# A change to a kernel

A Trainium2 kernel in raw Bass. Each change is traced through the code before it is run; then its result is given, and at the end why.

## The inputs

From the reference program:

~~~python
kernel_name = 'mk_gnn_preln_d2_gnn_r8_a943b3'
~~~

The reference program's inputs, by name, type and shape:

~~~text
x: float32 [1250, 512]
src: int32 [20000]
dst: int32 [20000]
edge_attr_64: float32 [20000, 64]
L0_gnn_W1: float32 [1088, 512]
L0_gnn_b1: float32 [512]
L0_gnn_W2: float32 [512, 512]
L0_gnn_b2: float32 [512]
L0_gnn_W3: float32 [1024, 512]
L0_gnn_b3: float32 [512]
L0_gnn_W4: float32 [512, 512]
L0_gnn_b4: float32 [512]
L0_gnn_gamma: float32 [512]
L0_gnn_beta: float32 [512]
L1_gnn_W_self: float32 [512, 512]
L1_gnn_W_neigh: float32 [512, 512]
L1_gnn_bias: float32 [512]
L1_gnn_gamma: float32 [512]
L1_gnn_beta: float32 [512]
~~~

## The kernel

This version passes the check below. Parts that the changes do not touch are left out, as marked.

~~~python
from contextlib import ExitStack
import numpy as np
import concourse.bass as bass
from concourse import mybir
F32 = mybir.dt.float32
F32R = mybir.dt.float32r
I32 = mybir.dt.int32
BF16 = mybir.dt.bfloat16
ALU = mybir.AluOpType
ACT = mybir.ActivationFunctionType
AX = mybir.AxisListType
P = 128
D = 512
C = D // P
DE = 64
N_NODES = 1250
N_EDGES = 20000
NT = -(-N_NODES // P)
NP = NT * P
NG = NT // 2
# ... lines 21 to 23 left out
PAIRS = ET // 2
QUADS = -(-ET // 4)
LAST_QUAD = ET - 4 * (QUADS - 1)
GW = 2 * P
# ... lines 28 to 35 left out
def build(nc, x, src_t, dst_t, dst_r, ea_t, ident_d, iota_d, w, v, out):
    assert NT % 2 == 0 and PAIRS % 2 == 1 and PAIRS >= 7 and QUADS % 2 == 0
    def scratch(name, shape, dt=F32):
        return nc.dram_tensor(name, shape, dt, kind="Internal").ap()
    tab_a = scratch("tab_a", [NP, D])
    tab_b = scratch("tab_b", [NP, D])
    tab_h = scratch("tab_h", [NP, D])
    tab_h2 = scratch("tab_h2", [NP, D])
# ... lines 44 to 46 left out
    with ctx:
        top = [-(-nc.sbuf_base // 64) * 64]
        def sb(name, shape, dt=F32):
            size = int(np.prod(shape[1:])) * (2 if dt == BF16 else 4)
            t = nc.alloc_sbuf_tensor_at(name, shape, dt, offset=top[0])
            top[0] += -(-size // 64) * 64
            assert top[0] <= nc.sbuf_usable_end, (name, top[0])
            return t
        def sem(name):
# ... lines 56 to 61 stand in the diff
        aggT = sb("aggT", [P, C + 1, NP])
        keep = sb("keep", [P, NG, 4 * GW])
        vec = {k: sb(f"vec_{k}", [P, D]) for k in ("b4", "gamma0", "beta0", "bias1", "gamma1", "beta1")}
        b3col = sb("b3col", [P, C])
        b2rows = sb("b2rows", [P, D], F32R)
        ones_r = sb("ones_r", [P, P], F32R)
        ones_b = sb("ones_b", [P, P], BF16)
        ident = sb("ident", [P, P])
        iota = sb("iota", [P, P])
        windows = sb("windows", [P, NT])
# ... lines 72 to 78 left out
        phase = top[0]
        w1c_raw = sb("w1c_raw", [P, D])
# ... lines 81 to 96 left out
        top[0] = phase
        ga = [sb(f"ga{q}", [P, 2, D]) for q in range(2)]
        gb = [sb(f"gb{q}", [P, 2, D]) for q in range(2)]
        idx_ab = [sb(f"idx_ab{q}", [P, 4], I32) for q in range(2)]
        r1 = sb("r1", [P, 2, D])
        r2 = [sb(f"r2{q}", [P, 2, D]) for q in range(2)]
        h1f = sb("h1f", [P, 2, D])
        h1_hi = [sb(f"h1_hi{q}", [P, C, GW], F32R) for q in range(2)]
        h1_lo = [sb(f"h1_lo{q}", [P, C, GW], F32R) for q in range(2)]
        ea_raw = [sb(f"ea_raw{q}", [P, GW]) for q in range(2)]
        ea_st = [sb(f"ea_st{q}", [P, GW], F32R) for q in range(2)]
        onehot = [sb(f"onehot{j}", [P, P]) for j in range(4)]
        end1 = top[0]
        top[0] = phase
        x1 = sb("x1", [P, NT, D])
        g_hi = sb("g_hi", [P, C, GW], F32R)
        g_lo = sb("g_lo", [P, C, GW], F32R)
        z3 = sb("z3", [P, 2, D])
        r3 = sb("r3", [P, 2, D])
        u_hi = sb("u_hi", [P, C, GW], F32R)
        u_lo = sb("u_lo", [P, C, GW], F32R)
# ... lines 118 to 123 stand in the diff
        gr = [a[:, j, :] for a in (z3, r3) for j in range(2)]
        gr += [a[:].bitcast(F32).rearrange("p c e -> p (c e)")[:, j * D:(j + 1) * D]
               for a in (g_hi, g_lo) for j in range(2)]
# ... lines 127 to 132 stand in the diff
        s_xin = [sem(f"x_in{j}") for j in range(2)]
        s_tabh = [sem(f"h_stored{j}") for j in range(2)]
        s_taba = [sem(f"a_stored{j}") for j in range(2)]
        s_tabb = [sem(f"b_stored{j}") for j in range(2)]
# ... lines 137 to 144 left out
        s_out = [sem(f"out_stored{j}") for j in range(2)]
# ... lines 146 to 148 left out
        s_apart = sem("apart")
        s_b2 = sem("b2_steps")
        s_whi = sem("w_hi_ready")
        s_wlo = sem("w_lo_ready")
# ... lines 153 to 173 left out
        s_e1, s_c1, s_q1, s_l1, s_x1 = (sem(f"mish1_{k}") for k in ("exp", "cap", "square", "log", "quotient"))
# ... lines 175 to 178 left out
        s_e2, s_c2, s_q2, s_l2, s_x2 = (sem(f"mish2_{k}") for k in ("exp", "cap", "square", "log", "quotient"))
# ... lines 180 to 183 left out
        s_edge_done = sem("agg_complete")
        s_pe_edge = sem("pe_edges_done")
        s_ghi = sem("agg_hi")
        s_gs = sem("agg_split")
        s_z3p = sem("z3_in_psum")
        s_z3 = sem("z3_ready")
        s_e3, s_c3, s_q3, s_l3, s_x3 = (sem(f"mish3_{k}") for k in ("exp", "cap", "square", "log", "quotient"))
        s_u = sem("u_ready")
        s_uhi = sem("u_hi_ready")
        s_us = sem("u_split")
        s_o4 = sem("out4_in_psum")
        s_hb = sem("h_plus_b4")
        s_y = sem("y_ready")
        s_bn2 = sem("ln2_stats")
        s_mv2 = sem("ln2_moments")
        s_ln2 = sem("ln2_log")
        s_rstd2 = sem("ln2_rstd")
        s_t2 = sem("ln2_steps")
        s_xb = sem("x_plus_beta")
        s_x1r = sem("x1_ready")
        s_nmr2 = sem("ln3_shift")
        s_h2 = sem("h2_ready")
        s_h2T = sem("h2T_in_psum")
        s_h2hi = sem("h2T_hi")
        s_h2s = sem("h2T_split")
        s_qps = sem("q_in_psum")
        s_q = sem("q_ready")
        s_idx3 = sem("gather3_index")
        s_hot3 = sem("onehot3_ready")
        s_seg3 = sem("segment3_in_psum")
        s_agg3 = sem("segment3_added")
# ... lines 215 to 222 stand in the diff
        s_h4 = sem("h4_ready")
        s_xb4 = sem("x1_plus_beta")
        s_bn4 = sem("ln4_stats")
        s_mv4 = sem("ln4_moments")
        s_ln4 = sem("ln4_log")
        s_rstd4 = sem("ln4_rstd")
        s_t4 = sem("ln4_steps")
        s_res = sem("result_ready")
        block = ctx.enter_context(nc.Block())
        wk = {k: W_ORDER.index(k) for k in W_ORDER}
# ... lines 233 to 238 stand in the diff
                body(g)
        def apart(eng):
            eng.sem_inc(s_apart, 1)
        def three_pass(pe, o, a_hi, a_lo, b_hi, b_lo, first, last):
# ... lines 243 to 246 left out
        def _(sp):
            def load_w(k):
                if k >= 2:
                    sp.wait_ge(s_wlo, k - 1)
                sp.dma_start(w_raw[k % 2][:], w[W_ORDER[k]].rearrange("(c p) n -> p c n", p=P)
                             ).then_inc(s_wraw[k % 2], 16)
            sp.dma_start(ident[:], ident_d).then_inc(s_const, 16)
# ... lines 254 to 263 left out
            for k in vec:
                sp.dma_start(vec[k][:], v[k].partition_broadcast(P)).then_inc(s_const, 16)
# ... lines 266 to 275 left out
            def stores(g, last):
                for j in range(2):
                    n = 2 * g + j
                    sp.wait_ge(s_h, n + 1)
                    sp.dma_start(tab_h[bass.ds(n * P, P), :], hout[j][:]).then_inc(s_tabh[j], 16)
                    if not last:
                        sp.dma_start(xin[j][:], x[bass.ds((n + 2) * P, P), :]).then_inc(s_xin[j], 16)
                for j in range(2):
                    n = 2 * g + j
                    sp.wait_ge(s_aev, n + 1)
                    sp.dma_start(tab_a[bass.ds(n * P, P), :], a_sb[j][:]).then_inc(s_taba[j], 16)
                    sp.wait_ge(s_bev, n + 1)
                    sp.dma_start(tab_b[bass.ds(n * P, P), :], b_sb[j][:]).then_inc(s_tabb[j], 16)
# ... lines 289 to 297 left out
            def load_ea(m, c):
                p = 2 * m + c
                for half in range(2):
                    sp.dma_start(ea_raw[c % 2][half * DE:(half + 1) * DE, :],
                                 ea_t[:, bass.ds(p * GW, GW)]).then_inc(s_ea[c % 2], 16)
            sp.wait_ge(s_pev, NG)
            for j in range(2):
                sp.wait_ge(s_taba[j], 16 * NG)
                sp.wait_ge(s_tabb[j], 16 * NG)
                sp.wait_ge(s_tabh[j], 16 * NG)
# ... lines 308 to 318 left out
            sp.wait_ge(s_edge_done, 1)
            sp.wait_ge(s_pe_edge, 1)
            def rows_in(g):
                for j in range(2):
                    n = 2 * g + j
                    sp.dma_start(xt[j][:], x[bass.ds(n * P, P), :]).then_inc(s_ht2[j], 16)
                    sp.dma_start(ht[j][:], tab_h[bass.ds(n * P, P), :]).then_inc(s_ht2[j], 16)
            def h2_out(g):
                for j in range(2):
                    n = 2 * g + j
                    sp.wait_ge(s_h2, n + 1)
                    sp.dma_start(tab_h2[bass.ds(n * P, P), :], h2o[j][:]).then_inc(s_h2st[j], 16)
            rows_in(0)
            with sp.Fori(0, NG - 1) as g:
                h2_out(g)
                sp.wait_ge(s_x1r, 2 * g + 2)
                rows_in(g + 1)
            h2_out(NG - 1)
            with sp.Fori(0, NG) as g:
# ... lines 338 to 344 stand in the diff
        @block.gpsimd
        def _(pool):
            pool.memset(b2raw[:], 0.0).then_inc(s_b2clear, 1)
            pool.memset(ones_b[:], 1.0).then_inc(s_ones, 1)
            pool.memset(aggT[:], 0.0).then_inc(s_zero, 1)
            def split_w(k):
                slot = W_SLOT[W_ORDER[k]]
                pool.wait_ge(s_whi, k + 1)
                pool.tensor_tensor(w_lo[slot][:], w_raw[k % 2][:], w_hi[slot][:].bitcast(F32),
                                   ALU.subtract).then_inc(s_wlo, 1)
            for k in range(4):
                split_w(k)
            def gather(m, c):
                p = 2 * m + c
                q = c % 2
                pool.tensor_copy(idx_ab[q][:, 0:2], src_i[:, bass.ds(2 * p, 2)]).then_inc(s_idx, 1)
                pool.tensor_copy(idx_ab[q][:, 2:4], dst_i[:, bass.ds(2 * p, 2)]).then_inc(s_idx, 1)
                pool.wait_ge(s_idx, 2 * p + 2)
                apart(pool)
# ... lines 364 to 372 left out
            for j in range(2):
                pool.wait_ge(s_tabh[j], 16 * NG)
                pool.wait_ge(s_taba[j], 16 * NG)
                pool.wait_ge(s_tabb[j], 16 * NG)
            pool.wait_ge(s_pev, NG)
# ... lines 378 to 381 left out
            def h1_low(m, c):
                p = 2 * m + c
                pool.wait_ge(s_h1hi, p + 1)
                pool.tensor_tensor(h1_lo[c % 2][:], h1f[:].rearrange("p a b -> p (a b)").rearrange(
                    "p (c e) -> p c e", c=C), h1_hi[c % 2][:].bitcast(F32), ALU.subtract).then_inc(s_h1s, 1)
# ... lines 387 to 392 left out
            with pool.Fori(0, (PAIRS - 3) // 2) as m:
                step(m, 0)
                step(m, 1)
            step((PAIRS - 3) // 2, 0)
# ... lines 397 to 408 stand in the diff
                t = 4 * quad
                if not first:
                    pool.wait_ge(s_seg3, t - 4)
                pool.tensor_copy(idx_r[h][:, 0:count], src_i[:, bass.ds(t, count)]).then_inc(s_idx3, 1)
                for j in range(count):
                    if j == 0:
                        pool.wait_ge(s_idx3, quad + 1)
                        apart(pool)
                    pool.indirect_dma_start(
                        out=gr[4 * h + j], out_offset=None, in_=tab_h2,
                        in_offset=bass.IndirectOffsetOnAxis(ap=idx_r[h][:, j:j + 1], axis=0)).then_inc(s_gr[4 * h + j], 16)
            gather3(0, 0, first=True)
            gather3(1, 1, first=True)
            with pool.Fori(1, ET // 8) as k:
                for h in range(2):
# ... lines 424 to 433 stand in the diff
            def nodes0(g):
                for j in range(2):
                    n = 2 * g + j
                    act.wait_ge(s_mv, n + 1)
# ... lines 438 to 441 left out
                    since(act, s_tabh[j], 16 * g)
                    act.activation(hout[j][:], xin[j][:], ACT.Relu, bias=rs0[:, j, 2:3],
                                   scale=rs0[:, j, 1:2]).then_inc(s_h, 1)
                for j in range(2):
                    n = 2 * g + j
                    act.wait_ge(s_aps, n + 1)
                    since(act, s_taba[j], 16 * g)
                    act.activation(a_sb[j][:], psum[:, 2 + j, :], ACT.Copy).then_inc(s_aev, 1)
                act.wait_ge(s_pps, g + 1)
                for c in range(C):
                    ins = act.activation(keep[:, bass.ds(g, 1), c * GW:(c + 1) * GW].rearrange("p a d -> p (a d)"),
# ... lines 453 to 456 left out
            def e1(m, c):
                act.wait_ge(s_pre1, 2 * m + c + 1)
                act.activation(r1[:], psum[:, 0:2, :], ACT.Exp).then_inc(s_e1, 1)
# ... lines 460 to 468 left out
            def e2(m, c):
                act.wait_ge(s_pre2, 2 * (2 * m + c) + 2)
                q = c % 2
                act.activation(r2[q][:], psum[:, 2 + 2 * q:4 + 2 * q, :], ACT.Exp, scale=-1.0).then_inc(s_e2, 1)
# ... lines 473 to 496 left out
            with act.Fori(0, (PAIRS - 3) // 2) as m:
                step(m, 1)
                step(m, 2)
            mm = (PAIRS - 3) // 2
            step(mm, 1)
            for c in (1, 2):
                sq2(mm, c)
                ln2(mm, c)
# ... lines 505 to 516 stand in the diff
                act.activation(r3[:], r3[:], ACT.Square, bias=1.0).then_inc(s_q3, 1)
                act.wait_ge(s_q3, g + 1)
# ... lines 519 to 536 stand in the diff
            def split_w(k):
                slot = W_SLOT[W_ORDER[k]]
                dve.wait_ge(s_wraw[k % 2], 16 * (k // 2 + 1))
                dve.tensor_copy(w_hi[slot][:], w_raw[k % 2][:]).then_inc(s_whi, 1)
            N_CONST = 16 * (1 + 3 + 2 + 1 + len(vec) + C + 2 + 2)
            def ln0(g, j):
                n = 2 * g + j
                dve.wait_ge(s_xin[j], 16 * g + 16)
                apart(dve)
                dve.bn_stats(bn0[:, j, :], xin[j][:]).then_inc(s_bn, 1)
                dve.wait_ge(s_bn, n + 1)
                apart(dve)
                dve.bn_aggr(mv0[:, j, :], bn0[:, j, :]).then_inc(s_mv, 1)
                dve.wait_ge(s_rstd, n + 1)
                dve.wait_ge(s_mv, n + 1)
                dve.tensor_scalar(rs0[:, j, 2:3], mv0[:, j, 0:1], -1.0, rs0[:, j, 1:2],
                                  ALU.mult, ALU.mult).then_inc(s_nmr, 1)
            def node_group(g):
                for j in range(2):
                    ln0(g, j)
                for j in range(2):
# ... lines 558 to 560 left out
                    pt = psum[:, j, :].rearrange("p (c e) -> p c e", c=C)
                    dve.tensor_copy(hT_hi[:, :, j * P:(j + 1) * P], pt).then_inc(s_hThi, 1)
                    dve.wait_ge(s_hThi, n + 1)
                    dve.tensor_tensor(hT_lo[:, :, j * P:(j + 1) * P], pt,
                                      hT_hi[:, :, j * P:(j + 1) * P].bitcast(F32), ALU.subtract).then_inc(s_hT, 1)
                for j in range(2):
# ... lines 567 to 569 left out
                    dve.tensor_tensor(b_sb[j][:], psum[:, 4 + j, :], b1b[:], ALU.add).then_inc(s_bev, 1)
# ... lines 571 to 579 left out
            dve.tensor_tensor(dr_span[:], dr_max[:], dr_min[:], ALU.subtract).then_inc(s_ix, 1)
            dve.tensor_copy(w1c_hi[:], w1c_raw[:]).then_inc(s_b2, 1)
            dve.tensor_scalar(b2rows[:], b2raw[:], -1.0, None, ALU.mult).then_inc(s_b2, 1)
            dve.wait_ge(s_b2, 2)
            dve.tensor_tensor(w1c_lo[:], w1c_raw[:], w1c_hi[:].bitcast(F32), ALU.subtract).then_inc(s_b2, 1)
            dve.scalar_tensor_tensor(b2rows[32:64, :], b2raw[32:64, :], -1.0, b2rows[32:64, :].bitcast(F32),
                                     ALU.mult, ALU.subtract).then_inc(s_b2, 1)
# ... lines 587 to 593 left out
            for j in range(4):
                of_quad = [a[:].rearrange("p (q b) -> p q b", b=4)[:, :, j] for a in (dst_rel, dst_f)]
                dve.tensor_tensor(of_quad[0], of_quad[1], base_b[:], ALU.subtract).then_inc(s_ix, 1)
            dve.wait_ge(s_ix, 11)
            dve.wait_ge(s_pps, NG)
            def ea_split(m, c):
# ... lines 600 to 604 left out
                dve.tensor_tensor(ea_st[q][DE:P, :], ea_raw[q][DE:P, :], ea_st[q][DE:P, :].bitcast(F32),
                                  ALU.subtract).then_inc(s_east, 1)
            def ab_sum(m, c):
# ... lines 608 to 611 left out
                dve.tensor_tensor(ga[q][:], ga[q][:], gb[q][:], ALU.add).then_inc(s_ab, 1)
# ... lines 613 to 618 left out
            def tail1(m, c):
# ... lines 620 to 622 left out
                for b in range(2):
                    dve.scalar_tensor_tensor(h1f[:, b, :], r1[:, b, :], 1.0, psum[:, b, :],
                                             ALU.subtract, ALU.mult).then_inc(s_h1, 1)
# ... lines 626 to 632 left out
            def tail2(m, c):
                q = c % 2
                dve.wait_ge(s_x2, 2 * m + c + 1)
                for j in range(2):
                    dve.scalar_tensor_tensor(r2[q][:, j, :], r2[q][:, j, :], 1.0, psum[:, 2 + 2 * q + j, :],
                                             ALU.subtract, ALU.mult).then_inc(s_msg, 1)
            def edges(sorted_tiles):
                def hots(m, c):
                    p = 2 * m + c
                    for j in range(2):
                        dve.tensor_scalar(onehot[2 * (c % 2) + j][:], iota[:, 0:P],
                                          dst_rel[:, bass.ds(2 * p + j, 1)], None, ALU.is_equal).then_inc(s_hot, 1)
                def add(m, c):
# ... lines 646 to 650 left out
                    dve.tensor_tensor(dst, dst, psum[:, 6 + c % 2, :].rearrange("p (c e) -> p c e", c=C),
                                      ALU.add).then_inc(s_agg, 1)
                def every_window(m, c):
                    p = 2 * m + c
                    for j in range(2):
                        t = 2 * p + j
                        with dve.Fori(0, NT // 2) as k:
                            for b in range(2):
                                nth = t * NT + 2 * k + b
                                dve.wait_ge(s_agg, nth + 1)
                                dve.tensor_scalar(onehot[b][:], iota[:], windows[:, bass.ds(2 * k + b, 1)],
                                                  dst_f[:, bass.ds(t, 1)], ALU.add, ALU.is_equal).then_inc(s_hot, 1)
                                dve.wait_ge(s_seg, nth + 1)
                                dst = aggT[:, 0:C, bass.ds((2 * k + b) * P, P)]
                                dve.tensor_tensor(dst, dst, psum[:, 6 + b, :].rearrange("p (c e) -> p c e", c=C),
                                                  ALU.add).then_inc(s_agg, 1)
# ... lines 667 to 684 left out
                if not sorted_tiles:
                    dve.sem_inc(s_agg, 1)
# ... lines 687 to 694 left out
                mm = (PAIRS - 5) // 2
# ... lines 696 to 700 left out
                if sorted_tiles:
                    hots(mm, 4)
                add_up(mm, 3)
                add_up(mm, 4)
                dve.wait_ge(s_agg, PAIRS if sorted_tiles else ET * NT + 1)
# ... lines 706 to 715 left out
            with dve.If(widest < P):
                edges(True)
            with dve.Else():
                edges(False)
# ... lines 720 to 793 stand in the diff
                    "p (c e) -> p c e", c=C + 1)
            def hot(t, j):
                for one in (one3, count3):
                    ins = dve.tensor_scalar(one[j][:], iota[:], dst_rel[:, bass.ds(t, 1)], None, ALU.is_equal)
                ins.then_inc(s_hot3, 1)
            def neighbours(sorted_tiles):
                if sorted_tiles:
                    def add(quad, b, count=4, more=4):
                        for j in range(4):
# ... lines 803 to 805 left out
                            if j == 0:
                                base = dve.value_load(base_b[0:1, bass.ds(quad, 1)], min_val=0, max_val=LAST_BASE)
                        dve.wait_ge(s_seg3, 4 * quad + count)
                        dve.wait_ge(s_agg3, quad)
                        dst = aggT[:, :, bass.ds(base, P)]
                        dve.tensor_tensor(dst, dst, seg3(b), ALU.add).then_inc(s_agg3, 1)
                    for j in range(4):
                        hot(j, j)
                    for b in range(2):
                        add(b, b)
                    with dve.Fori(1, (QUADS - 2) // 2) as k:
                        for b in range(2):
                            add(2 * k + b, b)
                    add(QUADS - 2, 0, more=LAST_QUAD)
                    add(QUADS - 1, 1, count=LAST_QUAD, more=0)
                    dve.wait_ge(s_agg3, QUADS)
                else:
                    dve.sem_inc(s_agg3, 1)
                    with dve.Fori(0, ET) as t:
                        with dve.Fori(0, NT // 2) as k:
                            for b in range(2):
                                nth = t * NT + 2 * k + b
                                dve.wait_ge(s_agg3, nth + 1)
                                for one in (one3, count3):
# ... lines 830 to 836 stand in the diff
            with dve.If(widest < P):
# ... lines 838 to 881 stand in the diff
            def square(o, lhs_hi, lhs_lo, name, e0, first=True, last=True):
                slot = W_SLOT[name]
                for c in range(C):
                    cols = slice(e0, e0 + P)
                    mm = three_pass(pe, o, lhs_hi[:, c, cols], lhs_lo[:, c, cols], w_hi[slot][:, c, :],
                                    w_lo[slot][:, c, :], first and c == 0, last and c == C - 1)
                return mm
            def turned(bank, name, rhs_hi, rhs_lo):
                slot = W_SLOT[name]
                for f in range(C):
                    o = psum[:, bank + f // 2, (f % 2) * GW:(f % 2 + 1) * GW]
                    for c in range(C):
                        cols = slice(f * P, (f + 1) * P)
                        mm = three_pass(pe, o, w_hi[slot][:, c, cols], w_lo[slot][:, c, cols], rhs_hi[:, c, :],
                                        rhs_lo[:, c, :], c == 0, c == C - 1)
                return mm
            pe.wait_ge(s_const, 16 * (1 + 3 + 2 + 1 + len(vec) + C + 2 + 2))
            def nodes0(g):
# ... lines 900 to 906 left out
                for j in range(2):
                    n = 2 * g + j
                    pe.wait_ge(s_hT, n + 1)
                    pe.wait_ge(s_wlo, 1)
                    since(pe, s_aev, 2 * g)
                    square(psum[:, 2 + j, :], hT_hi, hT_lo, "W1a", j * P).then_inc(s_aps, 1)
                    pe.wait_ge(s_wlo, 2)
                    since(pe, s_bev, 2 * g)
                    square(psum[:, 4 + j, :], hT_hi, hT_lo, "W1b", j * P).then_inc(s_bps, 1)
                pe.wait_ge(s_wlo, 3)
# ... lines 917 to 919 left out
            pe.wait_ge(s_wlo, 4)
# ... lines 921 to 923 left out
            def z1(m, c, first=False):
# ... lines 925 to 928 left out
                for f in range(C):
# ... lines 930 to 936 left out
                    for j in range(2):
                        oj = psum[:, f // 2, at + j * P:at + (j + 1) * P]
                        mm = pe.matmul(oj, ga[q][:, j, cols], ident[:], is_transpose=True, start=False, stop=j == 1)
                mm.then_inc(s_pre1, 1)
            def z2(m, c, early=False):
# ... lines 942 to 955 left out
                for j in range(2):
                    for k in range(C):
                        mm = pe.matmul(psum[:, 2 + 2 * q + j, :], h1_lo[q][:, k, j * P:(j + 1) * P],
                                       w_hi[slot][:, k, :], start=False, stop=k == C - 1)
                    mm.then_inc(s_pre2, 1)
            def edges(sorted_tiles):
                def sums(m, c, first=False):
# ... lines 963 to 968 left out
                    for f in range(C):
                        for j in range(2):
                            mm = pe.matmul(psum[:, 6 + q, f * P:(f + 1) * P], r2[q][:, j, f * P:(f + 1) * P],
                                           onehot[2 * q + j][:], start=j == 0, stop=j == 1)
                    mm.then_inc(s_seg, 1)
                def every_window(m, c, first=False):
                    p = 2 * m + c
                    q = c % 2
                    for j in range(2):
# ... lines 978 to 980 left out
                        with pe.Fori(0, NT // 2) as k:
                            for b in range(2):
                                pe.wait_ge(s_hot, t * NT + 2 * k + b + 1)
                                for f in range(C):
                                    mm = pe.matmul(psum[:, 6 + b, f * P:(f + 1) * P],
                                                   r2[q][:, j, f * P:(f + 1) * P], onehot[b][:],
                                                   start=True, stop=True)
                                mm.then_inc(s_seg, 1)
# ... lines 989 to 1002 left out
                mm = (PAIRS - 3) // 2
                with pe.Fori(1, mm) as m:
                    step(m, 1)
                    step(m, 2)
                step(mm, 1, more=False)
                step(mm, 2, more=False)
                add_up(mm, 1)
                add_up(mm, 2)
            z1(0, 0, first=True)
            pe.wait_ge(s_ix, 6)
            widest = pe.value_load(span_max[:], min_val=0, max_val=NP)
            with pe.If(widest < P):
                edges(True)
            with pe.Else():
# ... lines 1017 to 1043 stand in the diff
                              start=first and f == 0, stop=last and f == C - 1)
                return pe.matmul(psum[:, 2 * b + 1, 0:P], ones_b[:], count3[hot][:], start=first, stop=last)
            pe.wait_ge(s_q, NT)
            def quad3(use, b, count=4, early=False):
# ... lines 1048 to 1050 left out
                for j in range(count):
                    pe.wait_ge(s_gr[4 * b + j], 16 * (use + 1))
                    pe.wait_ge(s_hot3, 4 * quad + j + 1)
                    sum3(4 * b + j, j, b, j == 0, j == count - 1).then_inc(s_seg3, 1)
            def neighbours(sorted_tiles):
                if sorted_tiles:
                    for b in range(2):
                        quad3(0, b, early=True)
                    with pe.Fori(1, (QUADS - 2) // 2) as k:
# ... lines 1060 to 1063 left out
                else:
                    def windows(t, j, use):
                        pe.wait_ge(s_gr[j], 16 * use)
                        apart(pe)
# ... lines 1068 to 1075 stand in the diff
                            windows(8 * k + j, j, k + 1)
                    for j in range(ET % 8):
                        windows(ET // 8 * 8 + j, j, ET // 8 + 1)
            with pe.If(widest < P):
                neighbours(True)
# ... lines 1081 to 1090 stand in the diff
def kernel(x, src, dst, edge_attr_64, L0_gnn_W1, L0_gnn_b1, L0_gnn_W2, L0_gnn_b2, L0_gnn_W3, L0_gnn_b3,
           L0_gnn_W4, L0_gnn_b4, L0_gnn_gamma, L0_gnn_beta, L1_gnn_W_self, L1_gnn_W_neigh, L1_gnn_bias,
           L1_gnn_gamma, L1_gnn_beta):
    import concourse.bacc as bacc
# ... lines 1095 to 1098 left out
    src_p = np.concatenate([np.asarray(src), np.zeros(pad_edges, np.int32)])
    dst_p = np.concatenate([np.asarray(dst), np.full(pad_edges, N_NODES, np.int32)])
    ea = np.concatenate([np.asarray(edge_attr_64), np.zeros((EP - N_EDGES, DE), np.float32)])
    arrays = {
        "x": np.concatenate([np.asarray(x), np.zeros((NP - N_NODES, D), np.float32)]),
# ... lines 1104 to 1128 left out
~~~

## The check

Each version is built for the chip and then run in the instruction-level simulator with its race detector on. The run must end, and the outputs must be finite and agree with the reference within bounds. A version can fail by a data race, a semaphore race, a deadlock, NaN or inf, wrong values, a read of memory that it has not written, or a refusal by the build. The simulator fills memory that was never written with NaN and refuses most reads of bytes that still belong to an earlier tile.

## Change 1, to the kernel above

~~~diff
--- before.py
+++ after.py
@@ -56,6 +56,7 @@
             return ctx.enter_context(nc.semaphore(name))
         w_hi = [sb(f"w_hi{i}", [P, C, D], F32R) for i in range(4)]
         w_lo = [sb(f"w_lo{i}", [P, C, D], F32R) for i in range(4)]
+        w_raw_at = top[0]
         w_raw = [sb(f"w_raw{i}", [P, C, D]) for i in range(2)]
         w1c_hi = sb("w1c_hi", [P, D], F32R)
         w1c_lo = sb("w1c_lo", [P, D], F32R)
@@ -118,6 +119,7 @@
         xt = [sb(f"xt{j}", [P, D]) for j in range(2)]
         ht = [sb(f"ht{j}", [P, D]) for j in range(2)]
         h2o = [sb(f"h2o{j}", [P, D]) for j in range(2)]
+        degree = sb("degree", [P, NT])
         bn2 = sb("bn2", [P, 2, 6])
         mv2 = sb("mv2", [P, 2, 2])
         rs2 = sb("rs2", [P, 2, 4])
@@ -127,6 +129,8 @@
         idx_r = [sb(f"idx_r{h}", [P, 4], I32) for h in range(2)]
         one3 = [sb(f"one3{j}", [P, P]) for j in range(4)]
         count3 = [sb(f"count3{j}", [P, P], BF16) for j in range(4)]
+        h2s = [nc.alloc_sbuf_tensor_at(f"h2s{k}", [P, C, GW], F32R, offset=w_raw_at + k * C * GW * 4)
+               for k in range(2)]
         psum = ctx.enter_context(nc.psum_tensor("psum", [P, 8, D], F32))
         s_const = sem("const_in")
         s_wraw = [sem(f"w_raw_in{i}") for i in range(2)]
@@ -215,8 +219,10 @@
         s_n3 = sem("neighbours_complete")
         s_zero = sem("aggT_cleared")
         s_zero3 = sem("aggT_cleared_again")
-        s_deg = sem("degree_steps")
-        s_mean = sem("mean_ready")
+        s_winsum = sem("windows3_summed")
+        s_sum3 = sem("neighbour_sums")
+        s_degp = sem("degree_in_psum")
+        s_mean = sem("degree_steps4")
         s_mhi = sem("mean_hi")
         s_ms = sem("mean_split")
         s_nps = sem("neigh_in_psum")
@@ -233,6 +239,11 @@
         def since(eng, s, value):
             if not isinstance(value, int) or value > 0:
                 eng.wait_ge(s, value)
+        def one_ahead(eng, body):
+            body(0, ahead=True, behind=False)
+            with eng.Fori(1, NG - 1) as g:
+                body(g, ahead=True, behind=True)
+            body(NG - 1, ahead=False, behind=True)
         def over_groups(eng, body):
             body(0)
             with eng.Fori(1, NG) as g:
@@ -338,7 +349,7 @@
                 for j in range(2):
                     n = 2 * g + j
                     sp.wait_ge(s_res, n + 1)
-                    sp.dma_start(out[bass.ds(n * P, P), :], ht[j][:]).then_inc(s_out[j], 16)
+                    sp.dma_start(out[bass.ds(n * P, P), :], xt[j][:]).then_inc(s_out[j], 16)
             for j in range(2):
                 sp.wait_ge(s_out[j], 16 * NG)
                 sp.wait_ge(s_h2st[j], 16 * NG)
@@ -397,12 +408,36 @@
             step((PAIRS - 3) // 2, 1, False)
             step((PAIRS - 1) // 2, 0, False)
             split_w(7)
-            with pool.Fori(0, NG) as g:
-                for j in range(2):
-                    n = 2 * g + j
+            pool.wait_ge(s_edge_done, 1)
+            def agg_parts(g):
+                since(pool, s_z3p, g)
+                src = aggT[:, 0:C, bass.ds(g * GW, GW)]
+                pool.tensor_copy(g_hi[:], src).then_inc(s_ghi, 1)
+                pool.wait_ge(s_ghi, g + 1)
+                apart(pool)
+                pool.tensor_tensor(g_lo[:], src, g_hi[:].bitcast(F32), ALU.subtract).then_inc(s_gs, 1)
+            def u_low(g):
+                pool.wait_ge(s_uhi, g + 1)
+                pool.tensor_tensor(u_lo[:].rearrange("p c e -> p (c e)"), r3[:].rearrange("p a b -> p (a b)"),
+                                   u_hi[:].rearrange("p c e -> p (c e)").bitcast(F32),
+                                   ALU.subtract).then_inc(s_us, 1)
+            def rows(g):
+                for j in range(2):
                     pool.wait_ge(s_ht2[j], 32 * g + 32)
                     pool.tensor_tensor(ht[j][:], ht[j][:], vec["b4"][:], ALU.add).then_inc(s_hb, 1)
                     pool.tensor_tensor(xt[j][:], xt[j][:], vec["beta0"][:], ALU.add).then_inc(s_xb, 1)
+            agg_parts(0)
+            agg_parts(1)
+            rows(0)
+            u_low(0)
+            with pool.Fori(2, NG) as g:
+                agg_parts(g)
+                u_low(g - 1)
+                rows(g - 1)
+            u_low(NG - 1)
+            rows(NG - 1)
+            pool.wait_ge(s_gs, NG)
+            pool.memset(aggT[:], 0.0).then_inc(s_zero3, 1)
             for j in range(2):
                 pool.wait_ge(s_h2st[j], 16 * NG)
             def gather3(quad, h, count=4, first=False):
@@ -424,10 +459,17 @@
                     gather3(2 * k + h, h)
             for quad in range(ET // 8 * 2, -(-ET // 4)):
                 gather3(quad, quad % 2, min(4, ET - 4 * quad))
-            with pool.Fori(0, NT) as n:
-                pool.tensor_tensor(x1[:, bass.ds(n, 1), :].rearrange("p a d -> p (a d)"),
-                                   x1[:, bass.ds(n, 1), :].rearrange("p a d -> p (a d)"),
-                                   vec["beta1"][:], ALU.add).then_inc(s_xb4, 1)
+            def nodes4(g):
+                for j in range(2):
+                    n = 2 * g + j
+                    pool.wait_ge(s_mhi, n + 1)
+                    apart(pool)
+                    part = g_hi[:, :, j * P:(j + 1) * P]
+                    pool.tensor_tensor(g_lo[:, :, j * P:(j + 1) * P], aggT[:, 0:C, bass.ds(n * P, P)],
+                                       part.bitcast(F32), ALU.subtract).then_inc(s_ms, 1)
+                    x1n = x1[:, bass.ds(n, 1), :].rearrange("p a d -> p (a d)")
+                    pool.tensor_tensor(x1n, x1n, vec["beta1"][:], ALU.add).then_inc(s_xb4, 1)
+            over_groups(pool, nodes4)
         @block.scalar
         def _(act):
             act.preload_act_table_set(SET_NAME)
@@ -505,12 +547,12 @@
                 x2q(mm, c)
                 if c == 1:
                     e2(mm, 2)
-            def rstd(n, j, s_m, s_l, s_r, k):
+            def rstd(j, s_m, s_l, s_r, k):
                 act.wait_ge(s_m, k)
                 act.activation(rs2[:, j, 0:1], mv2[:, j, 1:2], ACT.Ln, bias=EPS).then_inc(s_l, 1)
                 act.wait_ge(s_l, k)
                 act.activation(rs2[:, j, 1:2], rs2[:, j, 0:1], ACT.Exp, scale=-0.5).then_inc(s_r, 1)
-            def nodes2(g):
+            def mish3(g):
                 act.wait_ge(s_c3, g + 1)
                 act.activation(r3[:], r3[:], ACT.Exp).then_inc(s_e3, 1)
                 act.wait_ge(s_e3, g + 1)
@@ -519,18 +561,55 @@
                 act.activation(r3[:], r3[:], ACT.Ln, bias=1.0).then_inc(s_l3, 1)
                 act.wait_ge(s_l3, g + 1)
                 act.activation(r3[:], r3[:], ACT.Exp, bias=LN2, scale=-1.0).then_inc(s_x3, 1)
-                for j in range(2):
-                    n = 2 * g + j
-                    rstd(n, j, s_mv2, s_ln2, s_rstd2, 2 * n + 1)
-                    rstd(n, j, s_mv2, s_ln2, s_rstd2, 2 * n + 2)
+            def u_high(g):
+                act.wait_ge(s_u, g + 1)
+                since(act, s_o4, 2 * g)
+                act.activation(u_hi[:].rearrange("p c e -> p (c e)"), r3[:].rearrange("p a b -> p (a b)"),
+                               ACT.Copy).then_inc(s_uhi, 1)
+            def h2_high(g):
+                for j in range(2):
+                    n = 2 * g + j
+                    act.wait_ge(s_h2T, n + 1)
+                    since(act, s_qps, 2 * g)
+                    act.activation(h2s[0][:, :, j * P:(j + 1) * P],
+                                   psum[:, 4 + j, :].rearrange("p (c e) -> p c e", c=C), ACT.Copy
+                                   ).then_inc(s_h2hi, 1)
+            def nodes2(g, ahead, behind):
+                if behind:
+                    h2_high(g - 1)
+                if ahead:
+                    mish3(g + 1)
+                for j in range(2):
+                    rstd(j, s_mv2, s_ln2, s_rstd2, 4 * g + j + 1)
+                if ahead:
+                    u_high(g + 1)
+                for j in range(2):
+                    rstd(j, s_mv2, s_ln2, s_rstd2, 4 * g + j + 3)
+                for j in range(2):
+                    n = 2 * g + j
                     act.wait_ge(s_nmr2, n + 1)
                     since(act, s_h2st[j], 16 * g)
                     act.activation(h2o[j][:], x1[:, bass.ds(n, 1), :].rearrange("p a d -> p (a d)"), ACT.Relu,
                                    bias=rs2[:, j, 2:3], scale=rs2[:, j, 1:2]).then_inc(s_h2, 1)
-            over_groups(act, nodes2)
-            with act.Fori(0, NG) as g:
-                for j in range(2):
-                    rstd(None, j, s_mv4, s_ln4, s_rstd4, 2 * g + j + 1)
+            mish3(0)
+            u_high(0)
+            act.wait_ge(s_wlo, 7)
+            one_ahead(act, nodes2)
+            h2_high(NG - 1)
+            def sum_high(g):
+                for j in range(2):
+                    n = 2 * g + j
+                    since(act, s_nps, n - 1 if not isinstance(g, int) or g else 0)
+                    act.activation(g_hi[:, :, j * P:(j + 1) * P], aggT[:, 0:C, bass.ds(n * P, P)], ACT.Copy
+                                   ).then_inc(s_mhi, 1)
+            act.wait_ge(s_sum3, 1)
+            sum_high(0)
+            with act.Fori(0, NG - 1) as g:
+                sum_high(g + 1)
+                for j in range(2):
+                    rstd(j, s_mv4, s_ln4, s_rstd4, 2 * g + j + 1)
+            for j in range(2):
+                rstd(j, s_mv4, s_ln4, s_rstd4, 2 * (NG - 1) + j + 1)
         @block.vector
         def _(dve):
             dve.memset(ones_r[:].bitcast(F32), 1.0).then_inc(s_ones_r, 1)
@@ -720,74 +799,77 @@
             split_w(7)
             dve.memset(z3[:, 0, 0:1], 0.0).then_inc(s_edge_done, 1)
             dve.wait_ge(s_edge_done, 1)
-            def group2(g):
-                since(dve, s_z3p, g)
-                src = aggT[:, 0:C, bass.ds(g * GW, GW)]
-                dve.tensor_copy(g_hi[:], src).then_inc(s_ghi, 1)
-                dve.wait_ge(s_ghi, g + 1)
-                dve.tensor_tensor(g_lo[:], src, g_hi[:].bitcast(F32), ALU.subtract).then_inc(s_gs, 1)
+            def z3_in(g):
                 dve.wait_ge(s_z3p, g + 1)
+                since(dve, s_u, g)
                 dve.tensor_tensor(z3[:].rearrange("p a b -> p (a b)"),
                                   keep[:, bass.ds(g, 1), :].rearrange("p a d -> p (a d)"),
                                   psum[:, 0:2, :].rearrange("p a b -> p (a b)"), ALU.add).then_inc(s_z3, 1)
                 dve.wait_ge(s_z3, g + 1)
+                since(dve, s_us, g)
                 dve.tensor_scalar(r3[:], z3[:], Z_CAP, None, ALU.min).then_inc(s_c3, 1)
+            def u_out(g):
                 dve.wait_ge(s_x3, g + 1)
                 dve.scalar_tensor_tensor(r3[:], r3[:], 1.0, z3[:], ALU.subtract, ALU.mult).then_inc(s_u, 1)
-                dve.wait_ge(s_u, g + 1)
-                dve.tensor_copy(u_hi[:].rearrange("p c e -> p (c e)"),
-                                r3[:].rearrange("p a b -> p (a b)")).then_inc(s_uhi, 1)
-                dve.wait_ge(s_uhi, g + 1)
-                dve.tensor_tensor(u_lo[:].rearrange("p c e -> p (c e)"), r3[:].rearrange("p a b -> p (a b)"),
-                                  u_hi[:].rearrange("p c e -> p (c e)").bitcast(F32),
-                                  ALU.subtract).then_inc(s_us, 1)
-                for j in range(2):
-                    n = 2 * g + j
-                    x1n = x1[:, bass.ds(n, 1), :].rearrange("p a d -> p (a d)")
+            def h2_low(g):
+                for j in range(2):
+                    n = 2 * g + j
+                    part = slice(j * P, (j + 1) * P)
+                    dve.wait_ge(s_h2hi, n + 1)
+                    dve.tensor_tensor(h2s[1][:, :, part], psum[:, 4 + j, :].rearrange("p (c e) -> p c e", c=C),
+                                      h2s[0][:, :, part].bitcast(F32), ALU.subtract).then_inc(s_h2s, 1)
+            def q_out(g):
+                for j in range(2):
+                    dve.wait_ge(s_qps, 2 * g + j + 1)
+                    dve.tensor_tensor(keep[:, bass.ds(g, 1), j * D:(j + 1) * D].rearrange("p a d -> p (a d)"),
+                                      psum[:, 6 + j, :], vec["bias1"][:], ALU.add).then_inc(s_q, 1)
+            def x1_of(n):
+                return x1[:, bass.ds(n, 1), :].rearrange("p a d -> p (a d)")
+            def moments(j, rows, k):
+                apart(dve)
+                dve.bn_stats(bn2[:, j, :], rows).then_inc(s_bn2, 1)
+                dve.wait_ge(s_bn2, k + 1)
+                apart(dve)
+                dve.bn_aggr(mv2[:, j, :], bn2[:, j, :]).then_inc(s_mv2, 1)
+            def nodes2(g, ahead, behind):
+                if ahead:
+                    z3_in(g + 1)
+                if behind:
+                    h2_low(g - 1)
+                for j in range(2):
+                    n = 2 * g + j
                     dve.wait_ge(s_o4, n + 1)
                     dve.wait_ge(s_hb, n + 1)
                     dve.tensor_tensor(ht[j][:], ht[j][:], psum[:, 2 + j, :], ALU.subtract).then_inc(s_y, 1)
                     dve.wait_ge(s_y, n + 1)
-                    apart(dve)
-                    dve.bn_stats(bn2[:, j, :], ht[j][:]).then_inc(s_bn2, 1)
-                    dve.wait_ge(s_bn2, 2 * n + 1)
-                    apart(dve)
-                    dve.bn_aggr(mv2[:, j, :], bn2[:, j, :]).then_inc(s_mv2, 1)
-                    dve.wait_ge(s_mv2, 2 * n + 1)
-                    dve.wait_ge(s_rstd2, 2 * n + 1)
-                    dve.tensor_scalar(ht[j][:], ht[j][:], mv2[:, j, 0:1], rs2[:, j, 1:2],
-                                      ALU.subtract, ALU.mult).then_inc(s_t2, 1)
-                    dve.wait_ge(s_t2, 2 * n + 1)
-                    dve.tensor_tensor(ht[j][:], ht[j][:], vec["gamma0"][:], ALU.mult).then_inc(s_t2, 1)
-                    dve.wait_ge(s_t2, 2 * n + 2)
+                    moments(j, ht[j][:], 4 * g + j)
+                if ahead:
+                    u_out(g + 1)
+                if behind:
+                    q_out(g - 1)
+                for j in range(2):
+                    dve.wait_ge(s_mv2, 4 * g + j + 1)
+                    dve.scalar_tensor_tensor(ht[j][:], ht[j][:], mv2[:, j, 0:1], vec["gamma0"][:],
+                                             ALU.subtract, ALU.mult).then_inc(s_t2, 1)
+                for j in range(2):
+                    n = 2 * g + j
+                    dve.wait_ge(s_rstd2, 4 * g + j + 1)
                     dve.wait_ge(s_xb, n + 1)
-                    dve.tensor_tensor(x1n, ht[j][:], xt[j][:], ALU.add).then_inc(s_x1r, 1)
+                    dve.wait_ge(s_t2, n + 1)
+                    dve.scalar_tensor_tensor(x1_of(n), ht[j][:], rs2[:, j, 1:2], xt[j][:],
+                                             ALU.mult, ALU.add).then_inc(s_x1r, 1)
                     dve.wait_ge(s_x1r, n + 1)
-                    apart(dve)
-                    dve.bn_stats(bn2[:, j, :], x1n).then_inc(s_bn2, 1)
-                    dve.wait_ge(s_bn2, 2 * n + 2)
-                    apart(dve)
-                    dve.bn_aggr(mv2[:, j, :], bn2[:, j, :]).then_inc(s_mv2, 1)
-                    dve.wait_ge(s_mv2, 2 * n + 2)
-                    dve.wait_ge(s_rstd2, 2 * n + 2)
+                    moments(j, x1_of(n), 4 * g + 2 + j)
+                for j in range(2):
+                    dve.wait_ge(s_mv2, 4 * g + 3 + j)
+                    dve.wait_ge(s_rstd2, 4 * g + 3 + j)
                     dve.tensor_scalar(rs2[:, j, 2:3], mv2[:, j, 0:1], -1.0, rs2[:, j, 1:2],
                                       ALU.mult, ALU.mult).then_inc(s_nmr2, 1)
-                for j in range(2):
-                    n = 2 * g + j
-                    pt = psum[:, 4 + j, :].rearrange("p (c e) -> p c e", c=C)
-                    part = slice(j * P, (j + 1) * P)
-                    dve.wait_ge(s_h2T, n + 1)
-                    dve.tensor_copy(u_hi[:, :, part], pt).then_inc(s_h2hi, 1)
-                    dve.wait_ge(s_h2hi, n + 1)
-                    dve.tensor_tensor(u_lo[:, :, part], pt, u_hi[:, :, part].bitcast(F32),
-                                      ALU.subtract).then_inc(s_h2s, 1)
-                for j in range(2):
-                    n = 2 * g + j
-                    dve.wait_ge(s_qps, n + 1)
-                    dve.tensor_tensor(keep[:, bass.ds(g, 1), j * D:(j + 1) * D].rearrange("p a d -> p (a d)"),
-                                      psum[:, 6 + j, :], vec["bias1"][:], ALU.add).then_inc(s_q, 1)
-            over_groups(dve, group2)
-            dve.memset(aggT[:], 0.0).then_inc(s_zero3, 1)
+            z3_in(0)
+            u_out(0)
+            one_ahead(dve, nodes2)
+            h2_low(NG - 1)
+            q_out(NG - 1)
             dve.wait_ge(s_zero3, 1)
             def seg3(b):
                 return psum[:, 2 * b:2 * b + 2, :].rearrange("p a b -> p (a b)")[:, 0:(C + 1) * P].rearrange(
@@ -830,7 +912,7 @@
                                     ins = dve.tensor_scalar(one[b][:], iota[:], windows[:, bass.ds(2 * k + b, 1)],
                                                             dst_f[:, bass.ds(t, 1)], ALU.add, ALU.is_equal)
                                 ins.then_inc(s_hot3, 1)
-                                dve.wait_ge(s_deg, nth + 1)
+                                dve.wait_ge(s_winsum, nth + 1)
                                 dst = aggT[:, :, bass.ds((2 * k + b) * P, P)]
                                 dve.tensor_tensor(dst, dst, seg3(b), ALU.add).then_inc(s_agg3, 1)
                     dve.wait_ge(s_agg3, ET * NT + 1)
@@ -838,44 +920,39 @@
                 neighbours(True)
             with dve.Else():
                 neighbours(False)
-            deg = aggT[:, C, :]
             dve.wait_ge(s_n3, 1)
-            dve.tensor_scalar(deg, deg, 1.0, None, ALU.max).then_inc(s_mean, 1)
+            dve.sem_inc(s_sum3, 1)
+            dve.wait_ge(s_degp, 1)
+            dve.tensor_scalar(degree[:], psum[:, 0, 0:NT], 1.0, None, ALU.max).then_inc(s_mean, 1)
             dve.wait_ge(s_mean, 1)
-            dve.reciprocal(deg, deg).then_inc(s_mean, 1)
+            dve.reciprocal(degree[:], degree[:]).then_inc(s_mean, 1)
             dve.wait_ge(s_mean, 2)
-            for c in range(C):
-                dve.tensor_tensor(aggT[:, c, :], aggT[:, c, :], deg, ALU.mult).then_inc(s_mean, 1)
-            dve.wait_ge(s_mean, 2 + C)
             def nodes4(g):
-                part = aggT[:, 0:C, bass.ds(g * GW, GW)]
-                since(dve, s_nps, 2 * g)
-                dve.tensor_copy(g_hi[:], part).then_inc(s_mhi, 1)
-                dve.wait_ge(s_mhi, g + 1)
-                dve.tensor_tensor(g_lo[:], part, g_hi[:].bitcast(F32), ALU.subtract).then_inc(s_ms, 1)
+                since(dve, s_res, 2 * g)
                 for j in range(2):
                     n = 2 * g + j
                     dve.wait_ge(s_nps, n + 1)
-                    since(dve, s_out[j], 16 * g)
-                    dve.tensor_tensor(ht[j][:], psum[:, 4 + j, :],
-                                      keep[:, bass.ds(g, 1), j * D:(j + 1) * D].rearrange("p a d -> p (a d)"),
-                                      ALU.add).then_inc(s_h4, 1)
+                    dve.scalar_tensor_tensor(ht[j][:], psum[:, 4 + j, :], degree[:, bass.ds(n, 1)],
+                                             keep[:, bass.ds(g, 1), j * D:(j + 1) * D].rearrange("p a d -> p (a d)"),
+                                             ALU.mult, ALU.add).then_inc(s_h4, 1)
                     dve.wait_ge(s_h4, n + 1)
                     apart(dve)
                     dve.bn_stats(bn2[:, j, :], ht[j][:]).then_inc(s_bn4, 1)
                     dve.wait_ge(s_bn4, n + 1)
                     apart(dve)
                     dve.bn_aggr(mv2[:, j, :], bn2[:, j, :]).then_inc(s_mv4, 1)
-                    dve.wait_ge(s_mv4, n + 1)
+                for j in range(2):
+                    dve.wait_ge(s_mv4, 2 * g + j + 1)
+                    dve.scalar_tensor_tensor(ht[j][:], ht[j][:], mv2[:, j, 0:1], vec["gamma1"][:],
+                                             ALU.subtract, ALU.mult).then_inc(s_t4, 1)
+                for j in range(2):
+                    n = 2 * g + j
                     dve.wait_ge(s_rstd4, n + 1)
-                    dve.tensor_scalar(ht[j][:], ht[j][:], mv2[:, j, 0:1], rs2[:, j, 1:2],
-                                      ALU.subtract, ALU.mult).then_inc(s_t4, 1)
-                    dve.wait_ge(s_t4, 2 * n + 1)
-                    dve.tensor_tensor(ht[j][:], ht[j][:], vec["gamma1"][:], ALU.mult).then_inc(s_t4, 1)
-                    dve.wait_ge(s_t4, 2 * n + 2)
                     dve.wait_ge(s_xb4, n + 1)
-                    dve.tensor_tensor(ht[j][:], ht[j][:], x1[:, bass.ds(n, 1), :].rearrange("p a d -> p (a d)"),
-                                      ALU.add).then_inc(s_res, 1)
+                    dve.wait_ge(s_t4, n + 1)
+                    since(dve, s_out[j], 16 * g)
+                    dve.scalar_tensor_tensor(xt[j][:], ht[j][:], rs2[:, j, 1:2], x1_of(n),
+                                             ALU.mult, ALU.add).then_inc(s_res, 1)
             over_groups(dve, nodes4)
         @block.tensor
         def _(pe):
@@ -1017,27 +1094,38 @@
                 edges(False)
             pe.sem_inc(s_pe_edge, 1)
             pe.wait_ge(s_wlo, 5)
-            def nodes2(g):
+            def z3_product(g):
                 pe.wait_ge(s_gs, g + 1)
                 since(pe, s_z3, g)
                 turned(0, "W3b", g_hi, g_lo).then_inc(s_z3p, 1)
-                pe.wait_ge(s_us, g + 1)
-                pe.wait_ge(s_wlo, 6)
-                for j in range(2):
-                    since(pe, s_y, 2 * g)
-                    square(psum[:, 2 + j, :], u_hi, u_lo, "W4", j * P).then_inc(s_o4, 1)
+            def h2_turned(g):
                 for j in range(2):
                     pe.wait_ge(s_h2, 2 * g + j + 1)
                     since(pe, s_h2s, 2 * g)
                     for c in range(C):
                         tr = pe.transpose(psum[:, 4 + j, c * P:(c + 1) * P], h2o[j][:, c * P:(c + 1) * P], ident[:])
                     tr.then_inc(s_h2T, 1)
-                pe.wait_ge(s_wlo, 7)
+            def q_product(g):
                 for j in range(2):
                     pe.wait_ge(s_h2s, 2 * g + j + 1)
                     since(pe, s_q, 2 * g)
-                    square(psum[:, 6 + j, :], u_hi, u_lo, "Ws", j * P).then_inc(s_qps, 1)
-            over_groups(pe, nodes2)
+                    square(psum[:, 6 + j, :], h2s[0], h2s[1], "Ws", j * P).then_inc(s_qps, 1)
+            def nodes2(g, ahead, behind):
+                if ahead:
+                    z3_product(g + 1)
+                if behind:
+                    h2_turned(g - 1)
+                pe.wait_ge(s_us, g + 1)
+                for j in range(2):
+                    since(pe, s_y, 2 * g)
+                    square(psum[:, 2 + j, :], u_hi, u_lo, "W4", j * P).then_inc(s_o4, 1)
+                if behind:
+                    q_product(g - 1)
+            z3_product(0)
+            pe.wait_ge(s_wlo, 7)
+            one_ahead(pe, nodes2)
+            h2_turned(NG - 1)
+            q_product(NG - 1)
             def sum3(j, hot, b, first=True, last=True):
                 for f in range(C):
                     pe.matmul(psum[:, 2 * b, f * P:(f + 1) * P], gr[j][:, f * P:(f + 1) * P], one3[hot][:],
@@ -1068,8 +1156,8 @@
                         with pe.Fori(0, NT // 2) as k:
                             for b in range(2):
                                 pe.wait_ge(s_hot3, t * NT + 2 * k + b + 1)
-                                sum3(j, b, b).then_inc(s_deg, 1)
-                        pe.wait_ge(s_deg, t * NT + NT)
+                                sum3(j, b, b).then_inc(s_winsum, 1)
+                        pe.wait_ge(s_winsum, t * NT + NT)
                         pe.sem_inc(s_seg3, 1)
                     with pe.Fori(0, ET // 8) as k:
                         for j in range(8):
@@ -1081,10 +1169,16 @@
             with pe.Else():
                 neighbours(False)
             pe.sem_inc(s_n3, 1)
+            pe.wait_ge(s_sum3, 1)
+            for n in range(NT):
+                mm = pe.matmul(psum[:, 0, n:n + 1], aggT[:, C, n * P:(n + 1) * P], ident[:, 0:1],
+                               start=True, stop=True)
+            mm.then_inc(s_degp, 1)
             pe.wait_ge(s_wlo, 8)
             def nodes4(g):
-                pe.wait_ge(s_ms, g + 1)
-                for j in range(2):
+                for j in range(2):
+                    n = 2 * g + j
+                    pe.wait_ge(s_ms, n + 1)
                     since(pe, s_h4, 2 * g)
                     square(psum[:, 4 + j, :], g_hi, g_lo, "Wn", j * P).then_inc(s_nps, 1)
             over_groups(pe, nodes4)
~~~

### Trace

1. The hunks in order.
- `w_raw_at` records the offset of `w_raw`.
- `degree` [P, NT] is added after `h2o`.
- `h2s` (two F32R tiles) is placed at `w_raw_at`.
- Semaphores: `s_deg` becomes `s_winsum`; `s_sum3` and `s_degp` are new.
- `one_ahead` is a new pipeline helper.
- SP stores `out` from `xt`.
- Pool takes the aggT split, u low half, aggT clear and the neighbour low half.
- ACT takes u high, h2 high and the sum high half.
- DVE is software-pipelined over groups and scales by `degree` after the product.
- PE is pipelined too, and turns the count row into a column in bank 0.

2. Does `h2s` overwrite live weights? `w_raw[0]` is C·D·4 = 8192 bytes. Each `h2s` is 4·256·4 = 4096, so both fill exactly `w_raw[0]`, which serves even k: 0, 2, 4, 6. The last is k=6. Pool's `split_w(6)` raises `s_wlo` to 7 after DVE's `s_whi`, which follows the load. ACT has `act.wait_ge(s_wlo, 7)` before any `h2_high`. k=7 uses `w_raw[1]`. `act.wait_ge(s_wlo, 7)` closes it.

3. Phase overlay, bytes from `phase`. x1 ends at 20480, g_hi 24576, g_lo 28672, z3 32768, r3 36864, u_hi 40960, u_lo 45056, xt 49152, ht 53248, h2o 57344. Old r2 lies at 20608 to 28800, mostly under g_hi and g_lo. Pool now writes these. `pool.wait_ge(s_edge_done, 1)` follows DVE's wait for `s_agg`, which follows every `s_seg` of the PE sums reading r2. `degree` starts at 57344, past end1 = 55424. Space grows by 64 bytes; the total cannot be formed because declarations are left out.

4. aggT and g_hi/g_lo. `agg_parts(g)` has `since(pool, s_z3p, g)`, so PE has read the prior parts. g_lo waits on `s_ghi`, g+1. The clear has `pool.wait_ge(s_gs, NG)` before it, so Pool's last reads are complete across its cores; DVE starts neighbours after `dve.wait_ge(s_zero3, 1)`. No other engine reads aggT between.

5. Does the pipeline cycle, with NG = 5? Trip 0: PE `z3_product(0)` needs `s_gs` 1. Pool `agg_parts(1)` needs `s_z3p` 1. DVE `z3_in(0)`, ACT `mish3(0)`, DVE `u_out(0)`, ACT `u_high(0)`, Pool `rows(0)` and `u_low(0)` follow. PE `nodes2(0)` runs `z3_product(1)` on `s_gs` 2 and `s_z3` 1, then o4 on `s_us` 1. DVE runs `z3_in(1)` on `s_us` 1, then y and moments; ACT `mish3(1)` precedes its rstd; DVE `u_out(1)` precedes the x1 step; ACT `u_high(1)` needs `s_o4` 2, already made. No cycle.

6. Middle trip g=2. Pool iteration 3 does `agg_parts(3)` on `s_z3p` 3, made by PE in trip 1, then `u_low(2)` and `rows(2)`. PE does `z3_product(3)`, then `h2_turned(1)` on `s_h2` 3 and 4, made by ACT in trip 1. ACT's `h2_high(1)` needs `s_h2T` 3 and 4 and `s_qps` 2, the latter from PE's trip 1. DVE's `h2_low(1)` follows, and PE `q_product(1)` comes after o4(2), which needs only `s_us` 3 and `s_y` 4. DVE `q_out(1)` lies after its y step. Everything needed is earlier. Last trip g=4: no ahead; Pool's trailing `u_low(4)` and `rows(4)` match, and the tails run h2 and q for group 4. No deadlock.

7. Reuse of buffers one trip apart. z3: `since(dve, s_u, g)`. r3: `since(dve, s_us, g)`, and u_low came after u_high, so both readers are done. u_hi: `since(act, s_o4, 2 * g)`; u_lo inherits this through `s_uhi`. h2s[0]: `since(act, s_qps, 2 * g)`. h2o: both the `s_h2st` wait and `h2_high(g - 1)` (its `s_h2T` wait) precede the rewrite, so store and transposes are done. xt and ht are reloaded only after `s_x1r` 2g+2.

8. PSUM. Banks 0-1 are rewritten after `s_z3`, 2-3 after `s_y` 2g, 4-5 after `s_h2s` 2g, 6-7 after `s_q` 2g. ACT and DVE both read bank 4+j; can they meet? `dve.wait_ge(s_h2hi, n + 1)` orders them. The Trainium skill's PSUM page calls same bank × quadrant access by two engines a collision; none is found.

9. Counts. `s_mv2` gets 4 per group: j gives 4g+1, 4g+2, then 4g+3, 4g+4. ACT waits `4 * g + j + 1` and `4 * g + j + 3`, in that order, and `s_ln2`/`s_rstd2` follow suit. `s_t2` is now one per node, awaited at n+1. mv2's second write comes after DVE waited `s_rstd2`, so ACT's first read is over. rs2 column 1 is rewritten only after `s_mv2` counts that follow DVE's use. At g=1 in the loop `2 * (g - 1)` gives a wait for 0, which is met at once.

10. Operands. `scalar_tensor_tensor` with psum bank 4+j has one PSUM tensor input, and `degree` is a pointer scalar; SBUF inputs start at partition 0. Pool touches no PSUM: its operands in this change are aggT, g, r3, u, ht, xt, x1 and `vec`. The page on PSUM forbids only PSUM access there. ((y − mean)·gamma)·rstd + (x + beta) equals the old product.

11. Degree. DVE has waited for all `s_agg3` and `s_n3` before `dve.sem_inc(s_sum3, 1)`, so bank 0 is free. Output column n is Σk aggT[k, C, nP+p]·ident[k, 0] = aggT[0, C, nP+p]. Is row 0 the count? `ones_b` as stationary puts the same count in every row, so yes. Ten starts in one bank use distinct columns and nothing accumulates; the PSUM page says a start clears bits, not data. `s_degp` sits on the last matmul, and matmuls complete in order. Then max with 1 and reciprocal, each awaited. (sum@Wn)/deg equals mean@Wn, so the value holds.

12. Final loop. g_hi is gr[4..5]; ACT writes after `s_sum3`, behind PE's last gather read. Part j for n needs PE's node n−2: `n - 1` is exactly that count (n=2 waits 1, n=9 waits 8). Pool's g_lo inherits it through `s_mhi`. ACT in trip g=0 runs `sum_high(1)` on `s_nps` 1 and 2, which need only Pool and `s_ms` 1, 2, then rstd on `s_mv4` 1, 2. Group 4's rstd comes after the loop. PE's `s_h4` 2g protects banks 4-5. No cycle.

13. Output and gathers. xt is written after `since(dve, s_out[j], 16 * g)` and stored after `s_res`. x1 gets beta1 on Pool once per n before `s_xb4` n+1; the earlier ACT reads ended before `s_h2st`. Gathers into z3, r3, g_hi, g_lo start after `s_h2st` 16·NG, behind every group's use.

14. No fault is found. The riskiest new access is ACT's write of `h2s[0]` over the weight staging, closed by `act.wait_ge(s_wlo, 7)`; next is the pipelined r3 reuse, closed by `since(dve, s_us, g)`. What remains is the unformed space total with 64 more bytes, and left-out lines. The forecast is a pass.

Verdict before the run: it passes the check (chance of passing: 85 in 100).

### Result

The version passed the check.

## Why change 1 passed

A near version failed with a data race:

~~~text
RaceCondition: Single-core race (core 0)
WRITE(ht0_135) without proper synchronization with prior op READ(ht0_135) which is DVE instruction #1594, but this WRITE is only synchronized with DVE instructions through #1593.
[cut]
~~~

From that version to this one:

~~~diff
--- before.py
+++ after.py
@@ -929,4 +929,5 @@
             dve.wait_ge(s_mean, 2)
             def nodes4(g):
+                since(dve, s_res, 2 * g)
                 for j in range(2):
                     n = 2 * g + j
~~~

The easiest place to break is the reuse of `ht[j]` in DVE's `nodes4`. The last instruction of group g-1, `dve.scalar_tensor_tensor(xt[j][:], ht[j][:], rs2[:, j, 1:2], x1_of(n),`, reads `ht[j]`. The first instruction of group g writes it.

Before the change the result was stored from `ht[j]`, and `since(dve, s_out[j], 16 * g)` stood ahead of that write. The store follows `s_res`, so the wait covered the old access. The change stores from `xt[j]` and moves the `s_out` wait down to guard `xt`. What now keeps `ht` right is `since(dve, s_res, 2 * g)`: both reads of group g-1 have completed before either `ht` is written.

The near version lacks only that line. Its message names a WRITE of `ht0_135` not ordered after a READ by DVE #1594, ordered only through #1593. The read is likely the j=0 result instruction and #1593 likely the j=1 gamma step, which the `s_t4` wait covers. `s_nps` cannot help: PE waits there for `s_ms`, which Pool raises, and for `s_h4`, and neither is ordered after that read.

The deciding rule comes from the message: the checker wants a completed wait or an explicit drain between a read and a later overwrite even on one engine, here DVE. Whether the chip would suffer without it is not run.

The trace in hindsight. The forecast was right. Step 12 came nearest with `s_h4`, and step 13 closed `xt` with `since(dve, s_out[j], 16 * g)`. Neither asked what protects `ht[j]` once the store leaves it, and `since(dve, s_res, 2 * g)` is never quoted, so the riskiest reuse went unchecked. Step 14 named the `h2s` overlay as riskiest; that overlay is sound but is not where the near version broke. The pass settles the open space total of step 3 for the build.

To carry over. When a result moves to another buffer and its store wait moves with it, look for what still orders the old buffer's last read before its next write, on the same engine too.
